# A change to a kernel

A Trainium2 kernel in raw Bass. Each change is traced through the code before it is run; then its result is given, and at the end why.

## The inputs

The reference program's inputs, by name, type and shape:

~~~text
x: float32 [8, 128, 256]
ctx_2048: float32 [8, 128, 256]
L0_xattn_encoding: float32 [2, 1, 1, 256, 8]
L0_xattn_Wq: float32 [128, 128]
L0_xattn_bq: float32 [128]
L0_xattn_Wk: float32 [128, 128]
L0_xattn_bk: float32 [128]
L0_xattn_Wv: float32 [128, 128]
L0_xattn_bv: float32 [128]
L0_xattn_Wm: float32 [128, 128]
L0_xattn_bm: float32 [128]
L0_ffn_gate_w: float32 [64, 256]
L0_ffn_w13: float32 [64, 256, 256]
L0_ffn_w2: float32 [64, 256, 128]
L1_ffn_router_w: float32 [16, 256]
L1_ffn_expert_bias: float32 [16]
L1_ffn_gate_proj: float32 [16, 256, 224]
L1_ffn_up_proj: float32 [16, 256, 224]
L1_ffn_down_proj: float32 [16, 224, 256]
~~~

## The kernel

This version passes the check below. Parts that the changes do not touch are left out, as marked.

~~~python
from contextlib import ExitStack
import numpy as np
import concourse.bass as bass
from concourse import mybir
P = 128
B = 8
D = 256
TOKENS = B * P
H = 16
HD = P // H
EPS = 1e-5
NEWTON = 3
GROUPS = ((0,), (1, 2), (3, 4, 5), (6, 7))
MOST = max(len(g) for g in GROUPS)
# ... lines 15 to 20 left out
DEEP = 4
ONES_PAIR = float(np.array([0x3F803F80], np.uint32).view(np.float32)[0])
VW = 32
F32 = mybir.dt.float32
BF16 = mybir.dt.bfloat16
I32 = mybir.dt.int32
# ... lines 27 to 30 left out
class Layer:
    def __init__(self, name, experts, chosen, inter, unroll):
        self.name, self.experts, self.chosen, self.inter, self.unroll = name, experts, chosen, inter, unroll
        self.chunks = -(-inter // P)
        self.width = inter // self.chunks
        self.lists = TOKENS // P
        self.columns = experts * self.lists
        most = TOKENS * chosen // P + experts - 1
        self.tiles = -(-most // unroll) * unroll
        self.least = TOKENS * chosen // P
        assert self.width * self.chunks == inter and self.tiles <= P
LAYER0 = Layer("l0_", 64, 8, 128, 8)
LAYER1 = Layer("l1_", 16, 4, 224, 6)
class Link:
    def __init__(self, engine, semaphore):
        self.engine, self.semaphore, self.count = engine, semaphore, 0
    def free(self, instruction):
        self.count += 1
        instruction.then_inc(self.semaphore, 1)
    def __call__(self, instruction):
        self.free(instruction)
        self.engine.wait_ge(self.semaphore, self.count)
class Space:
    def __init__(self, nc, stack, prefix):
        self.nc, self.stack, self.prefix = nc, stack, prefix
        self.semaphores = []
        stack.callback(self.clear)
    def sbuf(self, name, shape, dtype):
        return self.stack.enter_context(self.nc.sbuf_tensor(self.prefix + name, shape, dtype))
    def psum(self, name, shape, dtype=F32):
        return self.stack.enter_context(self.nc.psum_tensor(self.prefix + name, shape, dtype))
    def sem(self, name):
        self.semaphores.append(self.nc.alloc_semaphore(self.prefix + name))
        return self.semaphores[-1]
    def clear(self):
        if self.semaphores:
            self.nc.clear_and_free_semaphores(self.semaphores)
            self.nc.all_engine_barrier()
def span(group):
    return slice(group[0], group[-1] + 1)
class Norm:
    def __init__(self, nc, s, name, most):
# ... lines 73 to 79 stand in the diff
            link.free(nc.vector.bn_stats(self.stats[:, j, :], x[:, b, :]))
        link.engine.wait_ge(link.semaphore, link.count)
# ... lines 82 to 96 stand in the diff
class Operands:
    SLOTS = TERMS + PARTS
    FIRST, MIDDLE, LOW = slice(0, 7, 6), slice(3, 8, 4), slice(5, 9, 3)
    LOADS = PARTS + 1
    def __init__(self, s, parts_dram):
        self.parts_dram = parts_dram
        self.q = [s.sbuf(f"q_in{n}", [ROWS, H * D], BF16) for n in range(DEEP)]
        self.k = [s.sbuf(f"k_in{n}", [ROWS, H * D], BF16) for n in range(DEEP)]
        self.v = s.sbuf("v_in", [P, B, 2, H, VW], F32)
        self.parts = [s.sbuf(f"parts{n}", [P, self.SLOTS, D], BF16) for n in range(3)]
        self.stored = [s.sem(f"stored{n}") for n in range(3)]
        self.loaded = [s.sem(f"loaded{n}") for n in range(DEEP)]
        self.rows_set = s.sem("rows_set")
    def set_rows(self, nc, pool, n):
        nc.gpsimd.memset(self.k[n][0:TOP].bitcast(F32), 0.0)
        nc.gpsimd.memset(self.q[n][0:TOP].bitcast(F32), 0.0).then_inc(self.rows_set, 1)
        pool.wait_ge(self.rows_set, 2 * n + 1)
        nc.gpsimd.memset(self.k[n][TOP:ROWS].bitcast(F32), ONES_PAIR).then_inc(self.rows_set, 1)
# ... lines 115 to 120 stand in the diff
        row = 0
        for i in range(PARTS):
            m = PARTS - i
            k_from = self.parts_dram[b, TERMS:TERMS + m].rearrange("t (d h) n -> (t d) (h n)", h=H)
            engine.dma_start(self.k[n][row:row + m * HD, :], k_from).then_inc(self.loaded[n], 16)
            row += m * HD
def project_phase(nc, x, x_all, ctx, weights, biases, rotary, operands):
    parts_dram, parts, stored = operands.parts_dram, operands.parts, operands.stored
    with ExitStack() as stack:
        s = Space(nc, stack, "pj_")
        w = s.sbuf("w", [P, 4, P], F32)
        w_turned = s.sbuf("w_turned", [P, 2, P], F32)
        bias = s.sbuf("bias", [P, 7], F32)
# ... lines 134 to 140 left out
        full = [s.sbuf(f"full{n}", [P, 2, D], F32) for n in range(3)]
# ... lines 142 to 144 left out
        consts_loaded, link_v, x_loaded, c_loaded = (s.sem(n) for n in ("consts_loaded", "link_v", "x_loaded", "c_loaded"))
        first_x_loaded, first_c_loaded = s.sem("first_x_loaded"), s.sem("first_c_loaded")
        w_ready, normed, projected, roped = s.sem("w_ready"), s.sem("normed"), s.sem("projected"), s.sem("roped")
        summed, high_cut, rest_ready, mid_cut, low_cut = (
            s.sem(n) for n in ("summed", "high_cut", "rest_ready", "mid_cut", "low_cut"))
        ones_set, v_kept = s.sem("ones_set"), s.sem("v_kept")
        block = stack.enter_context(nc.Block())
        @block.sync
        def _(sp):
            sp.dma_start(x_all[:, 0, :], x[0]).then_inc(first_x_loaded, 16)
            sp.dma_start(w[:], weights).then_inc(consts_loaded, 16)
            sp.dma_start(c_in[:, 0, :], ctx[0]).then_inc(first_c_loaded, 16)
            sp.dma_start(bias[:], biases).then_inc(consts_loaded, 16)
            sp.dma_start(rot[:], rotary).then_inc(consts_loaded, 16)
            sp.dma_start(x_all[:, 1:, :], x[1:].rearrange("b p n -> p b n")).then_inc(x_loaded, 16)
            sp.dma_start(c_in[:, 1:, :], ctx[1:].rearrange("b p n -> p b n")).then_inc(c_loaded, 16)
            for b in range(B):
# ... lines 162 to 167 stand in the diff
            for b in range(B):
                n = b % 2
                if b >= 2:
                    pe.wait_ge(roped, b - 1)
                    pe.wait_ge(v_kept, b - 1)
                pe.wait_ge(normed, b + 1)
# ... lines 174 to 184 left out
        def _(dve):
# ... lines 186 to 189 left out
            for t in range(2):
                to = w_turned[:, t, :].rearrange("p (j s h) -> p j s h", s=2, h=H)
                of = w[:, t, :].rearrange("p (j s h) -> p j s h", s=2, h=H)
# ... lines 193 to 197 left out
            dve.wait_ge(normed, 1)
            norm(link, tuple(range(1, B)), x_all, x_norm, normed)
            for b in range(B):
# ... lines 201 to 213 left out
                nc.vector.tensor_tensor(full[b % 3][:], straight[:], turned[:], ALU.add).then_inc(summed, 1)
        @block.gpsimd
        def _(pool):
            def cut_low(b):
                n = b % 3
                pool.wait_ge(mid_cut, b + 1)
                nc.gpsimd.tensor_tensor(parts[n][:, Operands.LOW, :], rest[n][:], parts[n][:, Operands.MIDDLE, :],
                                        ALU.subtract).then_inc(low_cut, 1)
            for b in range(B):
                nc.gpsimd.memset(operands.v[:, b], 1.0).then_inc(ones_set, 1)
            for n in range(DEEP - 1):
                operands.set_rows(nc, pool, n)
            for b in range(B):
                n = b % 3
                pool.wait_ge(high_cut, b + 1)
                if b >= 3:
                    pool.wait_ge(low_cut, b - 2)
                nc.gpsimd.tensor_tensor(rest[n][:], full[n][:], parts[n][:, Operands.FIRST, :], ALU.subtract).then_inc(rest_ready, 1)
# ... lines 232 to 238 stand in the diff
                nc.scalar.activation(parts[b % 3][:, q_slot:q_slot + times, :], of[:, 0:1, :].broadcast_to([P, times, D]), ACT.Copy)
                return nc.scalar.activation(parts[b % 3][:, k_slot, :], of[:, 1, :], ACT.Copy)
            def cut_mid(b):
                act.wait_ge(rest_ready, b + 1)
                cut(b, rest[b % 3], TERMS - 3, 2, TERMS + 1).then_inc(mid_cut, 1)
            for b in range(B):
                n = b % 3
                act.wait_ge(ones_set, b + 1)
                act.wait_ge(projected, b + 1)
                nc.scalar.activation(operands.v[:, b, :, :, 0:HD], ps_v[b % 2][:].rearrange("p m (d h) -> p m h d", h=H),
                                     ACT.Copy).then_inc(v_kept, 1)
                act.wait_ge(summed, b + 1)
                if b >= 3:
                    act.wait_ge(stored[n], 16 * (b // 3))
# ... lines 253 to 263 stand in the diff
    LEAD = H + 4
    q_in, k_in, v_in, loaded = operands.q, operands.k, operands.v, operands.loaded
    with ExitStack() as stack:
        s = Space(nc, stack, "at_")
        top = s.sbuf("top", [P, 2 * H], F32)
        top_rest = s.sbuf("top_rest", [P, 2, 2 * HALF], F32)
# ... lines 270 to 280 left out
        zeros_set, tails_zeroed, link_g = s.sem("zeros_set"), s.sem("tails_zeroed"), s.sem("link_g")
        top_scored, top_found, parts_cut, rows_turned, rows_kept = (
            s.sem(n) for n in ("top_scored", "top_found", "parts_cut", "rows_turned", "rows_kept"))
        rows_placed = [s.sem(f"rows_placed{n}") for n in range(2)]
        scored, prob_ready, weighted, out_kept, link_v = (
            s.sem(n) for n in ("scored", "prob_ready", "weighted", "out_kept", "link_v"))
        stored = [s.sem(f"stored{n}") for n in range(2)]
        block = stack.enter_context(nc.Block())
        def columns(at, half=None):
            first = at % H * D + (half or 0) * P
            return slice(first, first + (D if half is None else P))
        @block.sync
        def _(sp):
            def place(hh):
                b, half = hh // 2, hh % 2
                sp.wait_ge(rows_kept, hh + 1)
                for i in range(PARTS):
# ... lines 298 to 305 stand in the diff
                if 2 * b + 3 < HALVES:
                    place(2 * b + 3)
                if b + DEEP < B:
                    sp.wait_ge(weighted, 4 * (b + 1))
                    operands.load(sp, b + DEEP)
                sp.wait_ge(out_kept, 2 * b + 2)
# ... lines 312 to 321 stand in the diff
            for hh in range(HALVES):
                half = hh % 2
                if hh >= 4:
                    for tail in tails:
                        share = -(-tail.shape[0] // (HALVES - 4))
                        first, end = (hh - 4) * share, min((hh - 3) * share, tail.shape[0])
# ... lines 328 to 334 left out
                tops = top[:, half * 2 * HALF:(half + 1) * 2 * HALF]
                part, rest = top_parts[:, half], top_rest[:, half]
                link(nc.gpsimd.tensor_scalar(top_cut[:], tops, -1.0, None, ALU.mult))
                link(nc.gpsimd.tensor_copy(part[:, 0, :], top_cut[:]))
                link(nc.gpsimd.tensor_tensor(rest, tops, part[:, 0, :], ALU.add))
# ... lines 340 to 342 left out
                nc.gpsimd.tensor_scalar(part[:, 2, :], rest, -1.0, None, ALU.mult).then_inc(parts_cut, 1)
            pool.wait_ge(tails_zeroed, 16 * pieces)
        @block.tensor
        def _(pe):
            def score_for_top(at):
                n = at // H % DEEP
                if at % H == 0:
                    pe.wait_ge(loaded[n], 16 * Operands.LOADS * (at // H // DEEP + 1))
# ... lines 351 to 356 left out
            def turn_tops(hh):
# ... lines 358 to 360 left out
                nc.tensor.transpose(ps_rows[0:PARTS * 2 * HALF, :], top_parts[:, hh % 2].rearrange("p i c -> p (i c)"),
                                    identity[:]).then_inc(rows_turned, 1)
# ... lines 363 to 372 left out
            def weigh(group, half):
                b, g = group // 4, group % 4
                if half == 0:
                    pe.wait_ge(prob_ready, 4 * group + 4)
# ... lines 377 to 408 left out
        def _(act):
# ... lines 410 to 414 left out
            def keep_out(pair):
                b = pair // 2
                act.wait_ge(weighted, 2 * pair + 2)
                if b >= 2:
                    act.wait_ge(stored[b % 2], 16 * (b // 2))
# ... lines 420 to 432 left out
class Kept:
    def __init__(self, s, layer):
        E, n = layer.experts, layer.name
        self.rank = s.sbuf(n + "rank", [P, B, E], F32)
        self.index = s.sbuf(n + "index", [P, B, 8], F32)
        self.weight = s.sbuf(n + "weight", [P, B, 8], F32)
        self.mask = s.sbuf(n + "mask", [P, B, E], BF16)
        self.row = s.sbuf(n + "row", [P, B, 8], I32)
        self.tile_column = s.sbuf(n + "tile_column", [1, P], I32)
        self.tile_expert = s.sbuf(n + "tile_expert", [1, P], I32)
        self.groups_between = s.sbuf(n + "groups_between", [1, 1], I32)
class Consts:
    def __init__(self, s):
        self.identity = s.sbuf("identity", [P, P], F32)
        self.earlier = s.sbuf("earlier", [P, P], BF16)
        self.ones = s.sbuf("ones", [P, P], BF16)
# ... lines 449 to 454 stand in the diff
        self.table, self.normed_dram = table, normed_dram
        E = layer.experts
        self.spare = 8 - layer.chosen
        self.norm = Norm(nc, s, "r_", MOST)
        self.x_norm = s.sbuf("r_norm", [P, B, D], F32)
        self.x_turned = [s.sbuf(f"r_turned_sb{n}", [P, 2, P], F32) for n in range(2)]
        self.logits = s.sbuf("r_logits", [P, MOST, E], F32)
        self.top = s.sbuf("r_top", [P, MOST], F32)
        self.expo = s.sbuf("r_expo", [P, MOST, E], F32)
        self.total = s.sbuf("r_total", [P, MOST], F32)
        self.share = s.sbuf("r_share", [P, MOST], F32)
        self.probs = s.sbuf("r_probs", [P, MOST, E + self.spare], F32)
        self.taken = s.sbuf("r_taken", [P, MOST, E + self.spare], F32)
        self.best = s.sbuf("r_best", [P, MOST, 8], F32)
        self.picks = s.sbuf("r_picks", [P, MOST, 8], F32)
        self.index = s.sbuf("r_index", [P, MOST, 8], U32)
        self.junk = s.sbuf("r_junk", [P, 8, E], F32)
        self.place = s.sbuf("r_place", [P, MOST, 8], F32)
        self.place_int = s.sbuf("r_place_int", [P, MOST, 8], I32)
        self.column = s.sbuf("r_column", [P, MOST, 8], I32)
        self.address = s.sbuf("r_address", [P, B, 8], I32)
        self.ps_turned = s.psum("r_ps_turned", [P, 2, P])
        narrow = s.psum("r_ps_narrow", [P, 2 * MOST + 1, E])
        self.ps_logits, self.ps_rank, self.ps_count = narrow[:, 0:MOST], narrow[:, MOST:2 * MOST], narrow[:, 2 * MOST]
        (self.normed, self.stored, self.turned, self.turned_kept, self.scored, self.logits_ready, self.expo_ready,
         self.mask_ready, self.ranked, self.rank_kept, self.places_ready, self.scattered) = (
            s.sem("r_" + n) for n in ("normed", "stored", "turned", "turned_kept", "scored", "logits_ready",
                                      "expo_ready", "mask_ready", "ranked", "rank_kept", "places_ready", "scattered"))
# ... lines 483 to 487 left out
    def dve_normalise(self, link, i, x):
        self.norm(link, GROUPS[i], x, self.x_norm, self.normed)
    def sp_store(self, sp, i):
        group = GROUPS[i]
        sp.wait_ge(self.normed, group[-1] + 1)
        sp.dma_start(self.normed_dram.rearrange("(b p) n -> p b n", p=P)[:, span(group), :],
                     self.x_norm[:, span(group), :]).then_inc(self.stored, 16)
    def sp_finish(self, sp):
        sp.wait_ge(self.stored, 16 * len(GROUPS))
    def pe_turn(self, pe, b):
        pe.wait_ge(self.normed, b + 1)
# ... lines 499 to 504 left out
    def act_keep_turned(self, act, b):
        act.wait_ge(self.turned, b + 1)
        if b >= 2:
            act.wait_ge(self.scored, b - 1)
        self.nc.scalar.activation(self.x_turned[b % 2][:], self.ps_turned[:], ACT.Copy).then_inc(self.turned_kept, 1)
# ... lines 510 to 517 left out
    def pe_turn_and_score(self, pe, i):
        group = GROUPS[i]
        self.pe_turn(pe, group[0])
        for b in group:
            if b != group[-1]:
                self.pe_turn(pe, b + 1)
            self.pe_score(pe, i, b)
    def dve_logits(self, dve, link, i):
        nc, n, E = self.nc, len(GROUPS[i]), self.layer.experts
        logits, top = self.logits[:, 0:n, :], self.top[:, 0:n]
        dve.wait_ge(self.scored, GROUPS[i][-1] + 1)
# ... lines 529 to 578 left out
    def dve_places(self, dve, link, i):
        nc, kept, layer, n, batches = self.nc, self.kept, self.layer, len(GROUPS[i]), span(GROUPS[i])
        place, place_int, column = self.place[:, 0:n, :], self.place_int[:, 0:n, :], self.column[:, 0:n, :]
        dve.wait_ge(self.ranked, i + 1)
        nc.vector.tensor_copy(kept.rank[:, batches, :], self.ps_rank[:, 0:n, :]).then_inc(self.rank_kept, 1)
# ... lines 584 to 592 left out
    def pool_scatter(self, pool, i):
        pool.wait_ge(self.places_ready, i + 1)
        for b in GROUPS[i]:
            for k in range(self.layer.chosen):
                to = bass.IndirectOffsetOnAxis(ap=self.address[:, b, k:k + 1], axis=0)
# ... lines 598 to 601 left out
def look_up(nc, link, layer, ramp, index, values, junk, found):
# ... lines 603 to 605 left out
    link.engine.wait_ge(link.semaphore, link.count)
def setup_phase(nc, consts, consts_f, token_numbers, tables):
    with ExitStack() as stack:
# ... lines 609 to 611 left out
        arrived, made, zeroed = s.sem("arrived"), s.sem("made"), s.sem("zeroed")
        block = stack.enter_context(nc.Block())
        @block.sync
        def _(sp):
# ... lines 616 to 618 left out
            for layer, table in tables:
                sp.dma_start(table.rearrange("(p c) a -> p (c a)", p=P), zeros[:, 0:layer.columns]).then_inc(zeroed, 16)
            sp.wait_ge(zeroed, 16 * len(tables))
        @block.vector
        def _(dve):
            nc.vector.memset(zeros[:], 0).then_inc(made, 1)
            dve.wait_ge(arrived, 32)
            nc.vector.tensor_copy(consts.identity[:], loaded[:, 0, :]).then_inc(made, 1)
            nc.vector.tensor_copy(consts.earlier[:], loaded[:, 1, :]).then_inc(made, 1)
            nc.vector.tensor_copy(consts.ramp[:], loaded[:, 2, :]).then_inc(made, 1)
            nc.vector.memset(consts.ones[:], 1.0).then_inc(made, 1)
            nc.vector.reduce_sum(consts.number[:], loaded[:, 1, :], AX_X).then_inc(made, 1)
# ... lines 631 to 721 stand in the diff
            def divide(b, j):
                dve.wait_ge(sums_turned, b + 1)
                sums = ps_sums[b % 2][:].rearrange("p a g (j v) -> p a g j v", v=VW)
# ... lines 725 to 734 stand in the diff
            def add(b):
# ... lines 736 to 759 stand in the diff
            for i in range(len(GROUPS)):
                routing.pool_scatter(pool, i)
            routing.pool_finish(pool)
def tiles_phase(nc, layer, consts, kept, table, normed_dram, up_dram, down_dram, rows_out):
    with ExitStack() as stack:
        s = Space(nc, stack, layer.name)
        E, U, C, W = layer.experts, layer.unroll, layer.chunks, layer.width
        lists = s.sbuf("lists", [P, layer.columns], I32)
        tile_column, tile_expert, groups_between = kept.tile_column, kept.tile_expert, kept.groups_between
        lists_loaded = s.sem("lists_loaded")
        up_w = [s.sbuf(f"up_w{u}", [P, 2, 2 * layer.inter], F32) for u in range(U)]
        down_w = [s.sbuf(f"down_w{u}", [W, C, D], F32) for u in range(U)]
        column = [s.sbuf(f"column{u}", [P, 1], I32) for u in range(U)]
        rows = [s.sbuf(f"rows{u}", [P, D], F32) for u in range(U)]
# ... lines 774 to 780 left out
        weights_loaded = [s.sem(f"weights_loaded{u}") for u in range(U)]
        gathered = [s.sem(f"gathered{u}") for u in range(U)]
        stored = [s.sem(f"stored{u}") for u in range(U)]
        column_copied, parted, turned, turned_kept, up_done, silu_done, inner_ready, down_done, out_kept = (
            s.sem(n) for n in ("column_copied", "parted", "turned", "turned_kept", "up_done", "silu_done",
# ... lines 786 to 790 left out
        def apart(engine):
            engine.sem_inc(parted, 1)
        @block.sync
        def _(sp):
            sp.dma_start(lists[:], table.rearrange("(p c) a -> p (c a)", p=P)).then_inc(lists_loaded, 16)
            last = groups(sp)
            def load(i, u):
                e = sp.value_load(tile_expert[0:1, bass.ds(i * U + u, 1)], min_val=0, max_val=E - 1)
                sp.dma_start(up_w[u][:], up_dram[bass.ds(e, 1)].rearrange("a p k n -> (a p) k n")).then_inc(weights_loaded[u], 16)
                sp.dma_start(down_w[u][:], down_dram[bass.ds(e, 1)].rearrange("a p k n -> (a p) k n")).then_inc(weights_loaded[u], 16)
# ... lines 801 to 825 left out
        def _(pe):
# ... lines 827 to 838 left out
            def up(i, u):
                pe.wait_ge(turned_kept, i * U + u + 1)
                pe.wait_ge(weights_loaded[u], i * 32 + 32)
# ... lines 842 to 865 left out
        def _(act):
            last = groups(act)
            def store(i, u):
                act.wait_ge(out_kept, i * U + u + 1)
                act.dma_start(rows_out[bass.ds(i * U + u, 1)].rearrange("a p n -> (a p) n"), out[u][:]).then_inc(stored[u], 16)
# ... lines 871 to 890 left out
            for u in range(U):
                act.wait_ge(stored[u], last * 16 + 32)
                apart(act)
        @block.vector
        def _(dve):
            last = groups(dve)
            for u in range(U):
                dve.sem_inc(stored[u], 16)
            def keep(i, u):
                dve.wait_ge(stored[u], i * 16 + 16)
                dve.wait_ge(down_done, i * U + u + 1)
                nc.vector.tensor_copy(out[u][:], ps_out[u % 2][:]).then_inc(out_kept, 1)
            def step(i, u, first=False):
# ... lines 904 to 906 left out
                nc.vector.tensor_tensor(inner[u % 2][:], silu[u % 2][:], ps_up[u % 2][:, 1, :], ALU.mult).then_inc(inner_ready, 1)
# ... lines 908 to 914 left out
class Plan:
    def __init__(self, nc, s, layer, consts, kept, routing):
        self.nc, self.layer, self.consts, self.kept, self.routing = nc, layer, consts, kept, routing
        E = layer.experts
        self.count = s.sbuf("p_count", [P, E], I32)
        self.tiles = s.sbuf("p_tiles", [P, E], F32)
        self.ends = [s.sbuf(f"p_ends{n}", [P, E], F32) for n in range(2)]
        self.first_row = s.sbuf("p_first_row", [P, E], F32)
        self.rank = s.sbuf("p_rank", [P, B, E], F32)
        self.junk = s.sbuf("p_junk", [P, 8, P], F32)
        self.groups = s.sbuf("p_groups", [P, P], F32)
        self.own = s.sbuf("p_own", [P, 8], F32)
        self.place = s.sbuf("p_place", [P, B, 8], F32)
        self.ps_count, self.ps_row = routing.ps_count, routing.ps_turned
        self.counted, self.own_ready, self.rows_ready = (s.sem("p_" + n) for n in ("counted", "own_ready", "rows_ready"))
    def pe_count(self, pe):
        pe.wait_ge(self.routing.rank_kept, len(GROUPS))
# ... lines 932 to 940 left out
    def dve_plan(self, dve, link):
        nc, layer, consts, kept = self.nc, self.layer, self.consts, self.kept
        E, U = layer.experts, layer.unroll
# ... lines 944 to 965 left out
        most = layer.tiles // U
# ... lines 967 to 980 left out
class Gather:
    DEEP = B
    def __init__(self, nc, s, layer, kept, rows_dram):
        self.nc, self.layer, self.kept = nc, layer, kept
        self.rows_dram = rows_dram.rearrange("t p n -> (t p) n")
        self.rows = [s.sbuf(f"g_rows{n}", [P, layer.chosen, D], F32) for n in range(self.DEEP)]
        self.gathered = [s.sem(f"g_gathered{n}") for n in range(self.DEEP)]
        self.summed = s.sem("g_summed")
    def pool_gather(self, pool, b):
        n = b % self.DEEP
        if b >= self.DEEP:
            pool.wait_ge(self.summed, b - self.DEEP + 1)
        for k in range(self.layer.chosen):
            of = bass.IndirectOffsetOnAxis(ap=self.kept.row[:, b, k:k + 1], axis=0)
            self.nc.gpsimd.indirect_dma_start(self.rows[n][:, k, :], None, self.rows_dram, of)\
                .then_inc(self.gathered[n], 16)
    def dve_sum(self, dve, link, b, x, out):
        nc, n, last = self.nc, b % self.DEEP, self.layer.chosen - 1
        dve.wait_ge(self.gathered[n], 16 * self.layer.chosen * (b // self.DEEP + 1))
# ... lines 1000 to 1005 left out
def features_phase(nc, consts, kept0, kept1, x_all, ctx, ctx_turned, rows_dram, gate_dram, gate_bias_dram, table, normed_dram):
    layer = LAYER1
    scale = 1.0 / float(np.sqrt(D))
    with ExitStack() as stack:
        s = Space(nc, stack, "ft_")
        gate = s.sbuf("gate", [P, 2, layer.experts], F32)
# ... lines 1012 to 1026 left out
        routing = Routing(nc, s, layer, kept1, consts, gate, gate_bias, table, normed_dram)
        plan = Plan(nc, s, layer, consts, kept1, routing)
        inputs_loaded, link_v = s.sem("inputs_loaded"), s.sem("link_v")
        normed, scored, top_known, expo_ready, vals_ready, attended, x_ready = (
            s.sem(n) for n in ("normed", "scored", "top_known", "expo_ready", "vals_ready", "attended", "x_ready"))
        block = stack.enter_context(nc.Block())
        STEPS = range(len(GROUPS) + 1)
        def of(i):
            return list(enumerate(GROUPS[i])) if i < len(GROUPS) else []
        @block.sync
        def _(sp):
            sp.dma_start(keys[:], ctx.rearrange("b p n -> p b n")).then_inc(inputs_loaded, 16)
            sp.dma_start(vals[:], ctx_turned.rearrange("b p k n -> p b k n")).then_inc(inputs_loaded, 16)
            sp.dma_start(gate[:], gate_dram).then_inc(inputs_loaded, 16)
# ... lines 1041 to 1052 left out
        def _(pe):
            pe.wait_ge(inputs_loaded, 64)
            for i in STEPS:
                for j, b in of(i):
                    pe.wait_ge(normed, b + 1)
# ... lines 1058 to 1064 left out
                for j, b in of(i):
                    pe.wait_ge(vals_ready, b + 1)
                    if b >= 2:
                        pe.wait_ge(x_ready, b - 1)
                    for c in range(2):
                        op = nc.tensor.matmul(ps_out[b % 2][:], vals_shared[:, j, c, :], expo[:, j, c, :], start=c == 0, stop=c == 1)
                    op.then_inc(attended, 1)
# ... lines 1072 to 1076 left out
        def _(act):
            for i in STEPS:
                if i >= 1:
                    routing.act_exponentials(act, i - 1)
                for j, b in of(i):
                    act.wait_ge(top_known, b + 1)
                    if i >= 1:
                        act.wait_ge(attended, b - j)
# ... lines 1085 to 1091 left out
        def _(dve):
            link = Link(dve, link_v)
            routing.dve_start(link)
            for i in STEPS:
                for j, b in of(i):
                    gather.dve_sum(dve, link, b, x_all[:, b, :], x_sum[:, b, :])
                if of(i):
                    dve.wait_ge(gather.summed, GROUPS[i][-1] + 1)
# ... lines 1100 to 1104 left out
                for j, b in of(i):
                    dve.wait_ge(scored, b + 1)
                    link(nc.vector.reduce_max(top[:, j, :], ps_scores[j][:], AX_X))
                    nc.vector.tensor_scalar(minus_top[:, j, :], top[:, j, :], -scale, None, ALU.mult).then_inc(top_known, 1)
# ... lines 1109 to 1118 left out
                for j, b in of(i):
                    dve.wait_ge(attended, b + 1)
                    nc.vector.tensor_tensor(x_all[:, b, :], x_sum[:, b, :], ps_out[b % 2][:], ALU.add).then_inc(x_ready, 1)
                if of(i):
                    dve.wait_ge(x_ready, GROUPS[i][-1] + 1)
                    routing.dve_normalise(link, i, x_all)
            plan.dve_plan(dve, link)
def last_phase(nc, kept, x_all, rows_dram, out):
    with ExitStack() as stack:
# ... lines 1128 to 1130 left out
        link_v, stored = s.sem("link_v"), s.sem("stored")
        block = stack.enter_context(nc.Block())
        @block.sync
        def _(sp):
            for b in range(B):
                sp.wait_ge(gather.summed, b + 1)
                sp.dma_start(out[b], x_sum[:, b, :]).then_inc(stored, 16)
            sp.wait_ge(stored, 16 * B)
# ... lines 1139 to 1143 left out
        def _(dve):
            link = Link(dve, link_v)
            for b in range(B):
                gather.dve_sum(dve, link, b, x_all[:, b, :], x_sum[:, b, :])
def two_layers(nc, x, ctx, ctx_turned, consts_f, token_numbers, weights, biases, rotary, gate0, up0, down0,
# ... lines 1149 to 1151 left out
    parts_dram = scratch("parts", [B, Operands.SLOTS, P, D], BF16)
    attended = scratch("attended", [B, P, 4, D])
    normed = [scratch(f"normed{n}", [TOKENS, D]) for n in range(2)]
    tables = [scratch(f"table{n}", [P * layer.columns, 1], I32) for n, layer in enumerate((LAYER0, LAYER1))]
    rows = [scratch(f"rows{n}", [layer.tiles, P, D]) for n, layer in enumerate((LAYER0, LAYER1))]
    with ExitStack() as stack:
        s = Space(nc, stack, "")
# ... lines 1159 to 1170 stand in the diff
        last_phase(nc, kept1, x_all, rows[1], out)
def laid_out(x, ctx_2048, L0_xattn_encoding, L0_xattn_Wq, L0_xattn_bq, L0_xattn_Wk, L0_xattn_bk, L0_xattn_Wv,
             L0_xattn_bv, L0_xattn_Wm, L0_xattn_bm, L0_ffn_gate_w, L0_ffn_w13, L0_ffn_w2, L1_ffn_router_w,
             L1_ffn_expert_bias, L1_ffn_gate_proj, L1_ffn_up_proj, L1_ffn_down_proj):
    at = np.arange(P)
    identity = np.eye(P, dtype=np.float32)
# ... lines 1177 to 1181 left out
    rotary = np.repeat(L0_xattn_encoding[:, 0, 0].transpose(2, 0, 1), H, axis=0)
# ... lines 1183 to 1217 left out
~~~

## The check

Each version is built for the chip and then run in the instruction-level simulator with its race detector on. The run must end, and the outputs must be finite and agree with the reference within bounds. A version can fail by a data race, a semaphore race, a deadlock, NaN or inf, wrong values, a read of memory that it has not written, or a refusal by the build. The simulator fills memory that was never written with NaN and refuses most reads of bytes that still belong to an earlier tile.

## Change 1, to the kernel above

~~~diff
--- before.py
+++ after.py
@@ -73,7 +73,7 @@
         self.nc = nc
         self.stats = s.sbuf(name + "stats", [P, most, 6], F32)
         self.mean_var = s.sbuf(name + "mean_var", [P, most, 2], F32)
-        self.root = s.sbuf(name + "root", [P, 2, most], F32)
+        self.root = s.sbuf(name + "root", [P, 4, most], F32)
     def __call__(self, link, group, x, x_norm, normed):
         nc, n = self.nc, len(group)
         for j, b in enumerate(group):
@@ -82,15 +82,16 @@
         for j in range(n):
             link.free(nc.vector.bn_aggr(self.mean_var[:, j, :], self.stats[:, j, :]))
         link.engine.wait_ge(link.semaphore, link.count)
-        variance, root, work = self.mean_var[:, 0:n, 1], self.root[:, 0, 0:n], self.root[:, 1, 0:n]
-        link(nc.vector.tensor_scalar(variance, variance, EPS, None, ALU.add))
-        link(nc.vector.tensor_scalar(work.bitcast(I32), variance.bitcast(I32), 1, None, ALU.logical_shift_right))
+        variance = self.mean_var[:, 0:n, 1]
+        root, work, half, full = (self.root[:, k, 0:n] for k in range(4))
+        link.free(nc.vector.tensor_scalar(half, variance, EPS, -0.5, ALU.add, ALU.mult))
+        link(nc.vector.tensor_scalar(full, variance, EPS, None, ALU.add))
+        link(nc.vector.tensor_scalar(work.bitcast(I32), full.bitcast(I32), 1, None, ALU.logical_shift_right))
         link(nc.vector.tensor_scalar(root.bitcast(I32), work.bitcast(I32), -1.0, float(0x5F3759DF), ALU.mult, ALU.add))
         for _ in range(NEWTON):
             link(nc.vector.tensor_tensor(work, root, root, ALU.mult))
-            link(nc.vector.tensor_tensor(work, work, variance, ALU.mult))
-            link(nc.vector.tensor_scalar(work, work, -0.5, 1.5, ALU.mult, ALU.add))
-            link(nc.vector.tensor_tensor(root, root, work, ALU.mult))
+            link(nc.vector.tensor_tensor(work, work, half, ALU.mult))
+            link(nc.vector.scalar_tensor_tensor(root, work, 1.5, root, ALU.add, ALU.mult))
         for j, b in enumerate(group):
             nc.vector.tensor_scalar(x_norm[:, b, :], x[:, b, :], self.mean_var[:, j, 0:1], self.root[:, 0, j:j + 1],
                                     ALU.subtract, ALU.mult).then_inc(normed, 1)
@@ -115,6 +116,8 @@
         pool.wait_ge(self.rows_set, 2 * n + 2)
     def load(self, engine, b):
         n = b % DEEP
+        if b < DEEP:
+            engine.wait_ge(self.rows_set, 2 * (b + 1))
         engine.wait_ge(self.stored[b % 3], 16 * (b // 3 + 1))
         q_from = self.parts_dram[b, 0:TERMS].rearrange("t (d h) n -> (t d) (h n)", h=H)
         engine.dma_start(self.q[n][0:STACK, :], q_from).then_inc(self.loaded[n], 16)
@@ -162,6 +165,8 @@
                 n = b % 3
                 sp.wait_ge(low_cut, b + 1)
                 sp.dma_start(parts_dram[b].rearrange("t p n -> p t n"), parts[n][:]).then_inc(stored[n], 16)
+                if 2 <= b < DEEP + 1:
+                    operands.load(sp, b - 2)
         @block.tensor
         def _(pe):
             pe.wait_ge(w_ready, 1)
@@ -232,7 +237,6 @@
                 if b >= 1:
                     cut_low(b - 1)
             cut_low(B - 1)
-            operands.set_rows(nc, pool, DEEP - 1)
         @block.scalar
         def _(act):
             def cut(b, of, q_slot, times, k_slot):
@@ -253,11 +257,8 @@
                 cut(b, full[n], 0, 3, TERMS).then_inc(high_cut, 1)
                 if b >= 1:
                     cut_mid(b - 1)
-                if 4 <= b < B - 1:
-                    act.wait_ge(operands.rows_set, 2 * (b - 3))
-                    operands.load(act, b - 4)
             cut_mid(B - 1)
-def attend_phase(nc, identity, operands, attended, tails):
+def attend_phase(nc, identity, operands, attended, tails, inputs):
     scale = 1.0 / float(np.sqrt(HD))
     HALF = H // 2
     HALVES = 2 * B
@@ -298,8 +299,7 @@
                     to = q_in[b % DEEP][TOP + i:TOP + i + 1, half * HALF * D:(half + 1) * HALF * D]
                     sp.dma_start(to.rearrange("a (r n) -> a r n", n=P),
                                  top_rows[half][i * 2 * HALF:(i + 1) * 2 * HALF, :]).then_inc(rows_placed[half], 16)
-            for b in range(B - 5, DEEP):
-                operands.load(sp, b)
+            operands.load(sp, DEEP - 1)
             for hh in range(3):
                 place(hh)
             for b in range(B):
@@ -312,10 +312,16 @@
                 sp.dma_start(attended[b], out[b % 2][:]).then_inc(stored[b % 2], 16)
                 if 2 * b + 4 < HALVES:
                     place(2 * b + 4)
+                if b == 1:
+                    inputs.load_weights(sp)
+                if 2 <= b < 2 + inputs.SUMS:
+                    sp.wait_ge(stored[b % 2], 16 * (b // 2))
+                    inputs.load_sums(sp, b - 2)
             for n in range(2):
                 sp.wait_ge(stored[n], 16 * (B // 2))
         @block.gpsimd
         def _(pool):
+            operands.set_rows(nc, pool, DEEP - 1)
             nc.gpsimd.memset(zeros[:], 0.0).then_inc(zeros_set, 1)
             pool.wait_ge(zeros_set, 1)
             link, pieces = Link(pool, link_g), 0
@@ -449,6 +455,22 @@
         self.ramp = s.sbuf("ramp", [P, P], F32)
         self.number = s.sbuf("number", [P, 1], F32)
         self.token = s.sbuf("token", [P, B], I32)
+class MergeInputs:
+    SUMS = 3
+    def __init__(self, s, attended, weights, biases, gate):
+        self.attended, self.weights, self.biases, self.gate_dram = attended, weights, biases, gate
+        self.w = s.sbuf("w", [P, P], F32)
+        self.bias = s.sbuf("bias", [P, 7], F32)
+        self.gate = s.sbuf("gate", [P, 2, LAYER0.experts], F32)
+        self.sums = [s.sbuf(f"sums_in{n}", [P, 4, D], F32) for n in range(self.SUMS)]
+        self.weights_loaded = s.sem("weights_loaded")
+        self.sums_loaded = [s.sem(f"sums_loaded{n}") for n in range(self.SUMS)]
+    def load_weights(self, sp):
+        sp.dma_start(self.w[:], self.weights[:, 3, :]).then_inc(self.weights_loaded, 16)
+        sp.dma_start(self.bias[:], self.biases).then_inc(self.weights_loaded, 16)
+        sp.dma_start(self.gate[:], self.gate_dram).then_inc(self.weights_loaded, 16)
+    def load_sums(self, sp, b):
+        sp.dma_start(self.sums[b % self.SUMS][:], self.attended[b]).then_inc(self.sums_loaded[b % self.SUMS], 16)
 class Routing:
     def __init__(self, nc, s, layer, kept, consts, gate, gate_bias, table, normed_dram):
         self.nc, self.layer, self.kept, self.consts, self.gate, self.gate_bias = nc, layer, kept, consts, gate, gate_bias
@@ -631,91 +653,86 @@
             dve.wait_ge(made, 6)
             nc.vector.tensor_scalar(consts.number[:], consts.number[:], -1.0, float(P - 1), ALU.mult, ALU.add).then_inc(made, 1)
             dve.wait_ge(made, 7)
-def merge_phase(nc, consts, kept, x_all, weights, biases, attended, gate_dram, table, normed_dram):
-    layer = LAYER0
+def merge_phase(nc, consts, kept, x_all, inputs, table, normed_dram):
+    layer, w, bias, sums_in = LAYER0, inputs.w, inputs.bias, inputs.sums
     with ExitStack() as stack:
         s = Space(nc, stack, "mg_")
-        w = s.sbuf("w", [P, P], F32)
-        bias = s.sbuf("bias", [P, 7], F32)
-        gate = s.sbuf("gate", [P, 2, layer.experts], F32)
-        sums_in = [s.sbuf(f"sums_in{n}", [P, 4, D], F32) for n in range(3)]
         share = s.sbuf("share", [P, MOST, 2, 4, 4], F32)
-        heads = [s.sbuf(f"heads{n}", [P, 2, P], F32) for n in range(2)]
+        heads = [s.sbuf(f"heads{n}", [P, 2, P], F32) for n in range(MOST)]
         merged = [s.sbuf(f"merged{n}", [P, D], F32) for n in range(2)]
         ps_sums = [s.psum(f"ps_sums{n}", [P, 2, 4, P]) for n in range(2)]
         ps_heads = s.psum("ps_heads", [P, 2, P])
         ps_merged = s.psum("ps_merged", [P, D])
-        routing = Routing(nc, s, layer, kept, consts, gate, None, table, normed_dram)
+        routing = Routing(nc, s, layer, kept, consts, inputs.gate, None, table, normed_dram)
         plan = Plan(nc, s, layer, consts, kept, routing)
-        weights_loaded, link_v = s.sem("weights_loaded"), s.sem("link_v")
-        in_loaded = [s.sem(f"in_loaded{n}") for n in range(3)]
+        link_v = s.sem("link_v")
         sums_turned, heads_ready, heads_turned, heads_kept, merged_ready, x_ready = (
             s.sem(n) for n in ("sums_turned", "heads_ready", "heads_turned", "heads_kept", "merged_ready", "x_ready"))
         block = stack.enter_context(nc.Block())
+        def of(i):
+            return GROUPS[i] if 0 <= i < len(GROUPS) else ()
         @block.sync
         def _(sp):
-            def load(b):
-                if b >= 3:
-                    sp.wait_ge(sums_turned, b - 2)
-                sp.dma_start(sums_in[b % 3][:], attended[b]).then_inc(in_loaded[b % 3], 16)
-            load(0)
-            sp.dma_start(w[:], weights[:, 3, :]).then_inc(weights_loaded, 16)
-            sp.dma_start(bias[:], biases).then_inc(weights_loaded, 16)
-            sp.dma_start(gate[:], gate_dram).then_inc(weights_loaded, 16)
-            load(1)
-            for b in range(2, B):
-                load(b)
+            for b in range(inputs.SUMS, B):
+                sp.wait_ge(sums_turned, b - inputs.SUMS + 1)
+                inputs.load_sums(sp, b)
             for i in range(len(GROUPS)):
                 routing.sp_store(sp, i)
             routing.sp_finish(sp)
         @block.tensor
         def _(pe):
             def turn_sums(b):
-                pe.wait_ge(in_loaded[b % 3], 16 * (b // 3 + 1))
+                n = b % inputs.SUMS
+                pe.wait_ge(inputs.sums_loaded[n], 16 * (b // inputs.SUMS + 1))
                 if b >= 2:
                     pe.wait_ge(heads_ready, b - 1)
                 for half in range(2):
                     for g in range(4):
-                        last = nc.tensor.transpose(ps_sums[b % 2][:, half, g, :],
-                                                   sums_in[b % 3][:, g, half * P:(half + 1) * P], consts.identity[:])
+                        last = nc.tensor.transpose(ps_sums[b % 2][:, half, g, :], sums_in[n][:, g, half * P:(half + 1) * P],
+                                                   consts.identity[:])
                 last.then_inc(sums_turned, 1)
-            pe.wait_ge(weights_loaded, 48)
+            def turn_heads(b):
+                pe.wait_ge(heads_ready, b + 1)
+                if b >= 1:
+                    pe.wait_ge(heads_kept, b)
+                for half in range(2):
+                    last = nc.tensor.transpose(ps_heads[:, half, :], heads[b % MOST][:, half, :], consts.identity[:])
+                last.then_inc(heads_turned, 1)
+            def merge(b):
+                pe.wait_ge(heads_kept, b + 1)
+                if b >= 1:
+                    pe.wait_ge(x_ready, b)
+                nc.tensor.matmul(ps_merged[:], w[:], merged[b % 2][:], start=True, stop=True).then_inc(merged_ready, 1)
+            pe.wait_ge(inputs.weights_loaded, 48)
             turn_sums(0)
             turn_sums(1)
             for i in range(len(GROUPS) + 1):
-                for b in GROUPS[i] if i < len(GROUPS) else ():
-                    pe.wait_ge(heads_ready, b + 1)
-                    if b >= 1:
-                        pe.wait_ge(heads_kept, b)
-                    for half in range(2):
-                        last = nc.tensor.transpose(ps_heads[:, half, :], heads[b % 2][:, half, :], consts.identity[:])
-                    last.then_inc(heads_turned, 1)
+                for b in of(i):
+                    turn_heads(b)
                     if b + 2 < B:
                         turn_sums(b + 2)
-                    pe.wait_ge(heads_kept, b + 1)
-                    if b >= 1:
-                        pe.wait_ge(x_ready, b)
-                    nc.tensor.matmul(ps_merged[:], w[:], merged[b % 2][:], start=True, stop=True).then_inc(merged_ready, 1)
+                if i >= 1:
+                    routing.pe_turn_and_score(pe, i - 1)
+                for b in of(i):
+                    merge(b)
                 if i >= 1:
                     routing.pe_rank(pe, i - 1)
-                if i < len(GROUPS):
-                    routing.pe_turn_and_score(pe, i)
             plan.pe_count(pe)
             plan.pe_rows(pe)
         @block.scalar
         def _(act):
-            act.wait_ge(weights_loaded, 48)
+            act.wait_ge(inputs.weights_loaded, 48)
             for i in range(len(GROUPS) + 1):
-                for b in GROUPS[i] if i < len(GROUPS) else ():
+                for b in of(i):
                     act.wait_ge(heads_turned, b + 1)
                     if b >= 2:
                         act.wait_ge(merged_ready, b - 1)
                     nc.scalar.activation(merged[b % 2][:], ps_heads[:].rearrange("p a n -> p (a n)"), ACT.Identity,
                                          bias=bias[:, 2:3]).then_inc(heads_kept, 1)
+                for b in of(i - 1):
+                    routing.act_keep_turned(act, b)
                 if i >= 1:
                     routing.act_exponentials(act, i - 1)
-                for b in GROUPS[i] if i < len(GROUPS) else ():
-                    routing.act_keep_turned(act, b)
         @block.vector
         def _(dve):
             link = Link(dve, link_v)
@@ -725,10 +742,10 @@
                 for half in range(2):
                     link.free(nc.vector.reciprocal(share[:, j, half], sums[:, half, :, :, HD]))
                 dve.wait_ge(link_v, link.count)
-                if b >= 2:
-                    dve.wait_ge(heads_turned, b - 1)
+                if b >= MOST:
+                    dve.wait_ge(heads_turned, b - MOST + 1)
                 for half in range(2):
-                    to = heads[b % 2][:, half, :].rearrange("p (d g j) -> p g j d", g=4, j=4)
+                    to = heads[b % MOST][:, half, :].rearrange("p (d g j) -> p g j d", g=4, j=4)
                     last = nc.vector.tensor_tensor(to, sums[:, half, :, :, 0:HD],
                                                    share[:, j, half].unsqueeze(3).broadcast_to([P, 4, 4, HD]), ALU.mult)
                 last.then_inc(heads_ready, 1)
@@ -736,24 +753,22 @@
                 dve.wait_ge(merged_ready, b + 1)
                 nc.vector.scalar_tensor_tensor(x_all[:, b, :], ps_merged[:], bias[:, 3:4], x_all[:, b, :],
                                                ALU.add, ALU.add).then_inc(x_ready, 1)
-            dve.wait_ge(weights_loaded, 48)
+            dve.wait_ge(inputs.weights_loaded, 48)
             routing.dve_start(link)
             for i in range(len(GROUPS) + 1):
-                group = GROUPS[i] if i < len(GROUPS) else ()
-                for j, b in enumerate(group):
+                for j, b in enumerate(of(i)):
                     divide(b, j)
-                    if j >= 1:
-                        add(b - 1)
                 if i >= 1:
                     routing.dve_logits(dve, link, i - 1)
-                if group:
-                    add(group[-1])
-                    dve.wait_ge(x_ready, group[-1] + 1)
+                for b in of(i):
+                    add(b)
                 if i >= 1:
                     routing.dve_choose(dve, link, i - 1)
+                if of(i):
+                    dve.wait_ge(x_ready, GROUPS[i][-1] + 1)
+                    routing.dve_normalise(link, i, x_all)
+                if i >= 1:
                     routing.dve_places(dve, link, i - 1)
-                if group:
-                    routing.dve_normalise(link, i, x_all)
             plan.dve_plan(dve, link)
         @block.gpsimd
         def _(pool):
@@ -1159,12 +1174,14 @@
         consts, kept0, kept1 = Consts(s), Kept(s, LAYER0), Kept(s, LAYER1)
         setup_phase(nc, consts, consts_f, token_numbers, [(LAYER0, tables[0]), (LAYER1, tables[1])])
         x_all = s.sbuf("x_all", [P, B, D], F32)
-        with ExitStack() as attention:
-            operands = Operands(Space(nc, attention, "op_"), parts_dram)
-            project_phase(nc, x, x_all, ctx, weights, biases, rotary, operands)
-            attend_phase(nc, consts.identity, operands, attended,
-                         [to[layer.least:] for layer, to in zip((LAYER0, LAYER1), rows)])
-        merge_phase(nc, consts, kept0, x_all, weights, biases, attended, gate0, tables[0], normed[0])
+        with ExitStack() as merging:
+            inputs = MergeInputs(Space(nc, merging, "mi_"), attended, weights, biases, gate0)
+            with ExitStack() as attention:
+                operands = Operands(Space(nc, attention, "op_"), parts_dram)
+                project_phase(nc, x, x_all, ctx, weights, biases, rotary, operands)
+                attend_phase(nc, consts.identity, operands, attended,
+                             [to[layer.least:] for layer, to in zip((LAYER0, LAYER1), rows)], inputs)
+            merge_phase(nc, consts, kept0, x_all, inputs, tables[0], normed[0])
         tiles_phase(nc, LAYER0, consts, kept0, tables[0], normed[0], up0, down0, rows[0])
         features_phase(nc, consts, kept0, kept1, x_all, ctx, ctx_turned, rows[0], gate1, gate1_bias, tables[1], normed[1])
         tiles_phase(nc, LAYER1, consts, kept1, tables[1], normed[1], up1, down1, rows[1])
~~~

### Trace

1. Hunks in order.
   - Norm: `self.root` grows from 2 to 4 rows; new `half` and `full`; a fused Newton step.
   - `load`: new wait on `rows_set` when `b < DEEP`.
   - Project SP: loads 0, 1, 2 are issued at b = 2, 3, 4.
   - Project pool: `set_rows(DEEP - 1)` is removed. Project ACT: its loads and their wait are removed.
   - Attend SP: `load(3)` alone; later `inputs.load_weights` at b = 1 and `inputs.load_sums` at b = 2, 3, 4. Attend pool: `set_rows(3)` first.
   - `MergeInputs`: new SBUF tensors and semaphores under `mi_`.
   - Merge: `heads` becomes three deep; PE, ACT and DVE loops are reordered over `of(i)`; SP loads only b = 3..7.
   - Top level: `merging` stack around attention and merge.

2. Norm arithmetic. `half` = (variance + EPS) * -0.5 and `full` = variance + EPS. `work` is root squared, then times `half`; root becomes `(work + 1.5) * root`. That is the old step with -0.5 moved into `half`. Are both new rows written before they are read? `link.free` on `half` adds one to the count, and the following `link(...)` waits for the count including it. The output reads `self.root[:, 0, ...]`, which is still the root. `scalar_tensor_tensor` with fp32 SBUF operands starting at the same partition is legal for the Vector engine. The values agree.

3. Does the early load overtake the fill of its rows? Project pool runs `set_rows` for n = 0, 1, 2, reaching `rows_set` 2, 4, 6 before its cutting loop. SP at b = 2 does `load(0)`: `rows_set` >= 2 and `stored[0]` >= 16. At b = 3, load(1) needs 4 and `stored[1]` >= 16; at b = 4, load(2) needs 6 and `stored[2]` >= 16. Each store was issued two trips earlier on the same SP stream, and pool needs nothing from SP to reach 6. No cycle here.

4. Can `stored[0]` >= 32 for load(3) be met by store 6 instead of store 3? ACT runs `act.wait_ge(stored[n], 16 * (b // 3))`, which is 32 for b = 6, before cutting part 6. Store 6 is therefore issued only after store 3 has landed. The Trainium skill's DMA page warns about two DMAs in flight on one semaphore; that wait keeps them apart.

5. `set_rows(3)` in attend: pool performs it first and raises `rows_set` to 7 and 8; SP's `load(3)` waits for 8. Pool waits on nothing of SP's before that. Later loads (b >= 4) skip the wait but follow `weighted`, by which time the buffer has been filled and used.

6. `load_sums` in attend. At b = 2, SP waits `stored[0]` >= 16, so store 0 has landed, then loads `attended[0]`. At b = 3, `stored[1]` >= 16 covers store 1; at b = 4, `stored[0]` >= 32 covers store 2. Store 2 shares `stored[0]` with store 0, but ACT's `keep_out` waits for 16 before overwriting `out[0]`, and SP's store 2 waits for `out_kept`. No mixed increments.

7. Space. The `mi_` tensors add 512 + 28 + 512 + 12288 bytes before padding during attention. The attend tensors are in omitted lines, so the total cannot be formed. Release order is last-in first-out: attention closes before merging.

8. Merge SP. b = 3 waits `sums_turned` >= 1, so slot 0 has been read; b = 7 waits 5, covering slot 1's previous holder, b = 4. PE waits `sums_loaded[n]` at 16, 32, 48. Consistent.

9. Merge `heads`. `divide(3)` waits `heads_turned` >= 1, `divide(5)` waits 3, `divide(7)` waits 5. These match three slots, so a group of three can be divided without waiting on its own turns.

10. Merge `merged`: `merged` still has two slots, while the new PE order keeps a whole group before merging any of it. Is a group of three possible? ACT's lines:
    `if b >= 2: act.wait_ge(merged_ready, b - 1)`, then the activation raising `heads_kept`.
    - i = 0, b = 0: no wait. PE then does `merge(0)`; `merged_ready` = 1.
    - i = 1, b = 1: no wait. b = 2: `merged_ready` >= 1, met. ACT goes on to `act_keep_turned(0)`, PE scores group 0, then `merge(1)` and `merge(2)`; `merged_ready` = 3.
    - i = 2, b = 3: needs 2, met. b = 4: needs 3, met. b = 5: needs 4, which only `merge(3)` supplies.

11. Where does PE stand in i = 2? It does `turn_heads(3)`, `turn_sums(5)`, `turn_heads(4)`, `turn_sums(6)`, `turn_heads(5)`, `turn_sums(7)`. `turn_heads(5)` waits `heads_kept` >= 5, which b = 4 gives. Next is `routing.pe_turn_and_score(pe, 1)` for group (1, 2), and only then `merge(3)`. That call does `pe_turn(1)`, `pe_turn(2)`, `pe_score(1)`, and so on.

12. Can PE get through it without ACT? `pe_score` must read `x_turned`, which only `act_keep_turned` writes, raising `turned_kept`; also `ps_turned` is a single PSUM tensor, so `pe_turn(2)` must follow the keep of b = 1. The PE lines that wait on `turned_kept` are left out, but that semaphore is what announces this data and nothing else printed can order the read. ACT's `act_keep_turned(act, 1)` comes in `for b in of(i - 1)`, after the whole loop over `of(2)`, hence after the b = 5 wait.

13. The ring: ACT waits `merged_ready` >= 4 from `merge(3)`; PE holds `merge(3)` behind scoring group 1; scoring group 1 needs `act_keep_turned(1)`, which stands behind ACT's wait. Each engine's stream is in program order, so no alternative issue breaks it. Did the old order avoid this? There PE merged each b before turning the next, so `merge(3)` preceded the keep of b = 5. DVE joins the stall at `dve_logits(1)`, which waits `scored` >= 3.

14. The other reorderings, briefly. `add` stays after `dve_logits`, and PE's `merge` waits `x_ready`. Within group (1, 2) `merge(2)` waits `x_ready` 2 from `add(1)`, which DVE reaches once group 0 is scored. `dve_normalise` moves before `dve_places`; the norm's scratch is protected because logits of group i wait on `scored`, which follows `normed`.

15. Weighing. The loads moved earlier and the Norm rewrite close. The stall at b = 5 in group (3, 4, 5) depends only on program order and fixed counts, so it should occur on every schedule, once groups 0 and 1 are merged. It rests on the unseen `turned_kept` wait in PE, which the data flow requires. The forecast is a deadlock in the merge phase.

Verdict before the run: it deadlocks (chance of passing: 4 in 100).

### Result

The version deadlocked.

~~~text
DeadlockException: Deadlock detected!
simulate(): machine quiescent with 23 timeline(s) still parked — deadlock:
  core 0 I-2890: parked on SemWait { wait: SyncWait { sync_type: semaphore, id: 104, ant_name: Some("mg_r_normed"), wait_mode: sem_ge_imm, wait_value: Some(6), wait_reg: None }, receive_overhead_ns: 0 }
  core 0 I-3020: parked on SemWait { wait: SyncWait { sync_type: semaphore, id: 107, ant_name: Some("mg_r_turned_kept"), wait_mode: sem_ge_imm, wait_value: Some(2), wait_reg: None }, receive_overhead_ns: 29 }
  core 0 I-3164: parked on SemWait { wait: SyncWait { sync_type: semaphore, id: 124, ant_name: Some("mg_merged_ready"), wait_mode: sem_ge_imm, wait_value: Some(4), wait_reg: None }, receive_overhead_ns: 8 }
  core 0 I-3353: parked on SemWait { wait: SyncWait { sync_type: semaphore, id: 108, ant_name: Some("mg_r_scored"), wait_mode: sem_ge_imm, wait_value: Some(3), wait_reg: None }, receive_overhead_ns: 7 }
[cut]
~~~

## Trying a fix

Steps 10 to 13 found it. I-3164 is parked on mg_merged_ready at 4, ACT's wait for b = 5; I-3020 on mg_r_turned_kept at 2, PE's scoring before merge(3); I-3353 on mg_r_scored at 3, DVE's dve_logits. The list is cut. MOST slots of `merged` hold a whole group.

~~~diff
--- before.py
+++ after.py
@@ -660,5 +660,5 @@
         share = s.sbuf("share", [P, MOST, 2, 4, 4], F32)
         heads = [s.sbuf(f"heads{n}", [P, 2, P], F32) for n in range(MOST)]
-        merged = [s.sbuf(f"merged{n}", [P, D], F32) for n in range(2)]
+        merged = [s.sbuf(f"merged{n}", [P, D], F32) for n in range(MOST)]
         ps_sums = [s.psum(f"ps_sums{n}", [P, 2, 4, P]) for n in range(2)]
         ps_heads = s.psum("ps_heads", [P, 2, P])
@@ -703,5 +703,5 @@
                 if b >= 1:
                     pe.wait_ge(x_ready, b)
-                nc.tensor.matmul(ps_merged[:], w[:], merged[b % 2][:], start=True, stop=True).then_inc(merged_ready, 1)
+                nc.tensor.matmul(ps_merged[:], w[:], merged[b % MOST][:], start=True, stop=True).then_inc(merged_ready, 1)
             pe.wait_ge(inputs.weights_loaded, 48)
             turn_sums(0)
@@ -726,7 +726,7 @@
                 for b in of(i):
                     act.wait_ge(heads_turned, b + 1)
-                    if b >= 2:
-                        act.wait_ge(merged_ready, b - 1)
-                    nc.scalar.activation(merged[b % 2][:], ps_heads[:].rearrange("p a n -> p (a n)"), ACT.Identity,
+                    if b >= MOST:
+                        act.wait_ge(merged_ready, b - MOST + 1)
+                    nc.scalar.activation(merged[b % MOST][:], ps_heads[:].rearrange("p a n -> p (a n)"), ACT.Identity,
                                          bias=bias[:, 2:3]).then_inc(heads_kept, 1)
                 for b in of(i - 1):
~~~

For b = 5 ACT now waits for merged_ready at 3, which merge(2) supplies in the trip before; b = 6 and 7 need 4 and 5, supplied by group (3, 4, 5). Each slot is still read before it is rewritten. The third slot adds 1024 bytes per partition to the merge phase, likely within room. The main risk is a hidden race, such as ps_logits and ps_rank sharing one tensor while dve_places now follows dve_normalise. Chance of passing: 86 in 100.

The patched version passed the check.

The run confirms that the counts no longer close a ring and that the build accepts the third slot; the patched version was not run on a chip. The patch cures the fault, gives up 1024 bytes per partition and keeps the new order. PE could instead run each group's first `merge` before `pe_turn_and_score`, at the cost of part of that order; that variant was not run. The forecast's sharing of one tensor by `ps_logits` and `ps_rank` is printed; the race was a guess that the check did not report. The lines in which PE would wait before it writes `ps_logits` again are left out, so for the last group, (6, 7), the order of that write and the read of `ps_rank` in `dve_places` cannot be read here.

## Why change 1 failed

The deciding rule comes from the code: a wait must not need an increment that stands behind it across in-order streams. Before the change PE merged each b before it turned the next, so two slots were enough. With three, every wait of ACT on `merged_ready` falls on an earlier group. A chip would hang too, since each engine runs its own stream and meets the others only through semaphores, as the Trainium skill's architecture page states; not run.

The trace in hindsight. Steps 10 to 13 decided it, and they hold.

Step 14 is false at "`add` stays after `dve_logits`": the old loop ran `add(b - 1)` after each `divide` with j >= 1, before `dve_logits`, and only the group's last `add` came after it. In the new loop all of them do. The outcome does not rest on this. The close of step 9 is too wide: it holds for the `heads_turned` waits, but `divide(5)` also waits `sums_turned` >= 6, and PE issues `turn_sums(5)` only after `turn_heads(3)`, a turn of the same group.

Step 12 inferred from the data flow that PE waits in left-out lines; the parked `mg_r_turned_kept` settles that such a wait exists. Step 7 left the space total open, and the simulated run shows that the build accepted it. The pass of the patched version supports the other closures only under the simulator, and no run tested one of those hunks alone.

To carry over. When a loop is regrouped so that one engine fills a whole group of buffers before another drains any, compare the slot count with the largest group, and check whether the draining step stands behind work that the filling engine does later.
